# A change to a kernel

A Trainium2 kernel in raw Bass. Each change is traced through the code before it is run; then its result is given, and at the end why.

## The inputs

From the reference program:

~~~python
kernel_name = 'mk_adj_preln_d2_adj_r2_d65c6b'
~~~

The reference program's inputs, by name, type and shape:

~~~text
x: float32 [128, 120, 512]
adj: float32 [120, 120]
L0_gnn_W1: float32 [512, 128]
L0_gnn_b1: float32 [128]
L0_gnn_W2: float32 [128, 512]
L0_gnn_b2: float32 [512]
L0_gnn_g_w: float32 [128, 120]
L0_gnn_g_b: float32 [128]
L0_gnn_th_w: float32 [128, 120]
L0_gnn_th_b: float32 [128]
L0_gnn_ph_w: float32 [128, 120]
L0_gnn_ph_b: float32 [128]
L0_gnn_wo_w: float32 [120, 128]
L0_gnn_wo_b: float32 [120]
L0_gnn_bn_gamma: float32 [120]
L0_gnn_bn_beta: float32 [120]
L0_gnn_bn_mean: float32 [120]
L0_gnn_bn_var: float32 [120]
L1_gnn_bias: float32 [512]
~~~

## The kernel

This version passes the check below. Parts that the changes do not touch are left out, as marked.

~~~python
import concourse.bass as bass
from concourse import mybir
from contextlib import ExitStack
def spectral_attention_mix(
    nc, x, adj, W1, b1, W2, b2, g_w, g_b, th_w, th_b, ph_w, ph_b,
    wo_w, wo_b, bn_gamma, bn_beta, bn_mean, bn_var, l1_bias, out,
):
    F32 = mybir.dt.float32
    ALU = mybir.AluOpType
    ACT = mybir.ActivationFunctionType
    AX = mybir.AxisListType
    B, N, D = x.shape
    H = W1.shape[1]
    C = g_w.shape[0]
    M = D // 2
    KC = D // 128
    MC = M // 128
    NA = N + 1
    EPS = 1e-5
    STEPS = N - 2
    HALF = N // 2
    F = 8
# ... lines 23 to 30 left out
    with ctx:
        def sb(name, shape):
            return ctx.enter_context(nc.sbuf_tensor(name, shape, F32))
        def sem(name):
            return ctx.enter_context(nc.semaphore(name))
        bank = [ctx.enter_context(nc.psum_tensor(f"bank{i}", [128, 512], F32)) for i in range(8)]
        ones = sb("ones", [128, 128])
        ident = sb("ident", [128, 128])
        ident15 = sb("ident15", [128, 128])
        after = sb("after", [128, 2 * N + 1])
        spike = sb("spike", [128, 2 * N + 1])
        below = sb("below", [128, N])
# ... lines 43 to 45 left out
        half = sb("half", [128, 2])
        adj_s = sb("adj_s", [N, N])
        w1_s = sb("w1_s", [128, KC, H])
        w2_s = sb("w2_s", [H, D])
        b2_s = sb("b2_s", [N, D])
        b1_s = sb("b1_s", [H, 1])
# ... lines 52 to 59 left out
        mixW = sb("mixW", [NA, N])
        U = sb("U", [N, N])
# ... lines 62 to 70 stand in the diff
        g_s = sb("g_s", [C, M])
        q_s = sb("q_s", [NA, M])
        Vg = sb("Vg", [128, 2, MC * N])
        p2 = sb("p2", [128, 2, KC, M])
        pT = sb("pT", [128, MC, D])
        mx = sb("mx", [128, 2, KC])
        nmx = sb("nmx", [128, 2, KC])
        rsum = sb("rsum", [128, 2, KC])
        rinv = sb("rinv", [128, 2, KC])
        xp = sb("xp", [N, 2, D])
        hp = sb("hp", [NA, 2, D])
        o2 = sb("o2", [N, 2, D])
        st1 = sb("st1", [N, 2, 6])
# ... lines 84 to 105 stand in the diff
        ne2r = sb("ne2r", [N, N])
        DD = sb("DD", [N, N, 2])
        Dl = sb("Dl", [N, HALF, 2, F])
        Qt = sb("Qt", [N, HALF, 2, F])
        rq = sb("rq", [N, 2, F])
        lam = sb("lam", [N, F])
        cnt = sb("cnt", [N, F])
        spread = sb("spread", [N, F, N])
# ... lines 114 to 123 left out
        S = sb("S", [N, N])
        QT = sb("QT", [N, N])
# ... lines 126 to 131 left out
        const = sem("const")
        v = sem("v")
# ... lines 134 to 146 stand in the diff
        hT_ready = sem("hT_ready")
        P_done = sem("P_done")
        P_ready = sem("P_ready")
        h1_done = sem("h1_done")
        h1_ready = sem("h1_ready")
# ... lines 152 to 170 left out
        st1_done = sem("st1_done")
        mv1_ready = sem("mv1_ready")
        nm1_ready = sem("nm1_ready")
        st2_done = sem("st2_done")
        mv2_ready = sem("mv2_ready")
        nm2_ready = sem("nm2_ready")
# ... lines 177 to 182 left out
        U4 = 4
# ... lines 184 to 186 left out
        class Batch:
            def __init__(self, j, n):
                self.j, self.n = j, n
            def exists(self):
                return self.j is not None or 0 <= self.n < B
            def plus(self, k):
                return Batch(self.j, self.n + k)
            def count(self, times=1, more=0):
                whole = times * (self.n + 1) + more
                return whole if self.j is None else self.j * (U4 * times) + whole
            def turn(self, slots, by=16):
                whole = by * (self.n // slots + 1)
# ... lines 199 to 208 stand in the diff
                for u in range(U4):
                    body(Batch(j, FIRST + u))
# ... lines 211 to 219 stand in the diff
            at = {"base": 0, "n": 0, "i": None, "per": 0}
            def here():
                if at["i"] is None:
                    return at["base"] + at["n"]
                return at["i"] * at["per"] + (at["base"] + at["n"])
            def step(ins):
                at["n"] += 1
                ins.then_inc(v, 1)
            def link(ins):
                step(ins)
                dve.wait_ge(v, here())
            def settle():
                dve.wait_ge(v, here())
            def looped(count, per, body):
                start = at["base"] + at["n"]
                with dve.Fori(0, count) as i:
                    at.update(base=start, n=0, i=i, per=per)
                    body(i)
                    assert at["n"] == per, (at["n"], per)
                at.update(base=start + count * per, n=0, i=None, per=0)
            def ttr(out_, a, b, acc, first=0.0):
                return dve.tensor_tensor_reduce(out=out_, in0=a, in1=b, scale=1.0, scalar=first,
                                                op0=ALU.mult, op1=ALU.add, accum_out=acc)
            def stt(out_, a, s_, b, op0, op1):
                return dve.scalar_tensor_tensor(out=out_, in0=a, scalar=s_, in1=b, op0=op0, op1=op1)
            def c1(k, w=1):
                return sc[:, k:k + w]
            I_N = ident[0:N, 0:N]
# ... lines 248 to 255 stand in the diff
            dve.tensor_scalar(c1(13), nodes[:, 4:5], EPS, None, ALU.add).then_inc(pow_in, 1)
            step(dve.tensor_reduce(c1(4), adj_s[:, :], AX.X, ALU.add))
            dve.wait_ge(pe, 3)
            step(dve.tensor_reduce(c1(5), AT, AX.X, ALU.add))
            step(ttr(junk[:, :], adj_s[:, :], I_N, c1(6)))
            dve.tensor_copy(gwT[:, :], bank[4][0:NA, 0:C])
            step(dve.tensor_copy(phT[:, :], bank[5][0:NA, 0:C]))
            link(dve.tensor_tensor(tb[:, :], adj_s[:, :], AT, op=ALU.add))
            link(dve.tensor_scalar(tb[:, :], tb[:, :], 0.5, None, ALU.mult))
# ... lines 265 to 271 stand in the diff
            link(dve.tensor_tensor(c1(15), nodes[:, 1:2], c1(14), op=ALU.mult))
            step(dve.tensor_scalar(wos[:, :], wo_s[:, :], c1(15), None, ALU.mult))
            link(dve.tensor_tensor(c1(16), nodes[:, 0:1], nodes[:, 3:4], op=ALU.subtract))
            step(stt(IB[:, N:NA], c1(16), c1(15), nodes[:, 2:3], ALU.mult, ALU.add))
# ... lines 276 to 323 stand in the diff
            link(dve.tensor_scalar(ne2[:, :], ne2[:, :], 1e-20, -1.0, ALU.max, ALU.mult))
            link(dve.tensor_copy(ne2r[:, 0:N - 1], ne2[:, 0:N - 1][:, ::-1]))
            STEP, LOW = c1(22), c1(23)
            def sturm_counts():
                step(dve.tensor_tensor(
                    Dl[:, :, :, :].rearrange("p i s f -> p (i s) f"),
                    DD[:, 0:HALF, :].rearrange("p i s -> p (i s)").unsqueeze(2).broadcast_to([N, N, F]),
                    lam[:, :].unsqueeze(1).broadcast_to([N, N, F]), op=ALU.subtract))
                settle()
                link(dve.tensor_copy(Qt[:, 0, :, :], Dl[:, 0, :, :]))
                for i in range(1, HALF):
                    link(dve.reciprocal(rq[:, :, :], Qt[:, i - 1, :, :]))
                    step(stt(Qt[:, i, 0, :], rq[:, 0, :], ne2[:, i - 1:i], Dl[:, i, 0, :], ALU.mult, ALU.add))
                    link(stt(Qt[:, i, 1, :], rq[:, 1, :], ne2[:, N - 1 - i:N - i], Dl[:, i, 1, :], ALU.mult, ALU.add))
                link(dve.reciprocal(rq[:, 0, :], Qt[:, HALF - 1, 0, :]))
                link(stt(Qt[:, HALF - 1, 1, :], rq[:, 0, :], ne2[:, HALF - 1:HALF], Qt[:, HALF - 1, 1, :], ALU.mult, ALU.add))
# ... lines 340 to 343 left out
            link(dve.tensor_tensor(spread[:, :, :], ident[0:N, 0:N].unsqueeze(1).broadcast_to([N, F, N]),
                                   cnt[:, :].unsqueeze(2).broadcast_to([N, F, N]), op=ALU.mult))
            mark['spread'] = here()
# ... lines 347 to 353 stand in the diff
            step(dve.tensor_scalar(LOW, c1(26), GRID, LO, ALU.mult, ALU.add))
            link(dve.memset(STEP, GRID / F))
            def refine(p):
                settle()
                link(dve.tensor_scalar(lam[:, :], fvec[0:N, :], STEP, LOW, ALU.mult, ALU.add))
                sturm_counts()
                link(dve.tensor_scalar(cnt[:, :], cnt[:, :], jcol[0:N, :], 0.0, ALU.is_le, ALU.add, accum_out=c1(24)))
                link(stt(LOW, c1(24), STEP, LOW, ALU.mult, ALU.add))
                step(dve.tensor_scalar(STEP, STEP, 1.0 / F, None, ALU.mult))
# ... lines 363 to 401 left out
            ttr(junk[:, :], z[:, :], z[:, :], c1(18)).then_inc(pow_in, 1)
            dve.wait_ge(powed, 3)
# ... lines 404 to 442 left out
            for k, q in ((2, 0), (6, 2)):
                link(dve.tensor_tensor(c1(33), quarters[:, q:q + 1], quarters[:, q + 1:q + 2], op=ALU.is_ge))
                choose(c1(34), c1(33), cut(10, k - 1), cut(10, k + 1))
                choose(cut(10, k), cut(6, k), cut(7, k), c1(34))
            link(dve.tensor_tensor(c1(33), k7[:, 9, 0:1], k7[:, 9, 1:2], op=ALU.is_ge))
            choose(c1(34), c1(33), cut(10, 2), cut(10, 6))
            choose(c1(35), cut(6, 4), cut(7, 4), c1(34))
            link(dve.tensor_scalar(z[:, :], z[:, :], c1(35), None, ALU.mult))
# ... lines 451 to 457 stand in the diff
            step(dve.tensor_copy(UT0[:, :], bank[3][0:N, 0:N]))
            mark['u0'] = here()
            dve.wait_ge(pe, 9)
            step(stt(NSw[:, :], bank[0][0:N, 0:N], -0.5, ident15[0:N, 0:N], ALU.mult, ALU.add))
            mark['ns'] = here()
            dve.wait_ge(pe, 10)
            step(dve.tensor_copy(U[:, :], bank[1][0:N, 0:N]))
            step(dve.tensor_tensor(UTI[0:N, :], I_N, bank[2][0:N, 0:N], op=ALU.add))
            mark['u'] = here()
# ... lines 467 to 472 left out
            def norm_stats(b, src, st, mv, st_done, mv_ready):
                dve.bn_stats(st[:, b.n % 2, :], src).then_inc(st_done, 1)
                dve.wait_ge(st_done, b.count())
                dve.memset(sc[:, 36:37], 0.0)
                dve.bn_aggr(mv[:, b.n % 2, :], st[:, b.n % 2, :]).then_inc(mv_ready, 1)
            def pool_pairs(b, src, dst, done, pooled, used):
                dve.wait_ge(done, b.count())
                wait(dve, used, b.count(more=-1))
                dve.tensor_reduce(dst[:, :], src[0:C, :].rearrange("p (m two) -> p m two", two=2),
                                  AX.X, ALU.max).then_inc(pooled, 1)
            def row_max(b, k):
# ... lines 484 to 486 left out
                                  AX.X, ALU.max).then_inc(mx_ready, 1)
                dve.wait_ge(mx_ready, b.count(2, k - 1))
# ... lines 489 to 495 stand in the diff
                    dve.reciprocal(rinv[:, s, :], rsum[:, s, :]).then_inc(inv_ready, 1)
                    dve.wait_ge(inv_ready, c.count())
                    for k in range(KC):
                        last = dve.tensor_scalar(p2[:, s, k, :], p2[:, s, k, :], rinv[:, s, k:k + 1], None, ALU.mult)
                    last.then_inc(p_ready2, 1)
                if b.exists():
                    pool_pairs(b, bank[0], phi, phi_done, phi_pooled, q_done)
                    pool_pairs(b, bank[1], g_s, g_done, g_pooled, vg_done)
                if d.exists():
                    s = d.n % 2
                    dve.wait_ge(mix_done, d.count())
# ... lines 507 to 516 stand in the diff
                    norm_stats(c, xp[:, c.n % 2, :], st2, mv2, st2_done, mv2_ready)
                if b.exists():
                    row_max(b, 0)
                if a.exists():
                    dve.wait_ge(x2_done, a.count())
                    dve.tensor_tensor(x2a[0:N, a.n % 4, :], bank[1][0:N, :], b2_s[:, :], op=ALU.add).then_inc(x2_ready, 1)
                if b.exists():
                    row_max(b, 1)
            steps(dve, vector_step)
        @block.sync
        def _(sp):
            def load(dst, src):
                sp.dma_start(dst, src).then_inc(loaded, 16)
# ... lines 530 to 535 left out
            for dst, w, bias in ((gwb, g_w, g_b), (phb, ph_w, ph_b), (thb, th_w, th_b)):
                load(dst[:, 0:N], w)
                load(dst[:, N:NA], column(bias))
            load(w1_s[:, :, :], W1.rearrange("(k p) h -> p k h", p=128))
            load(w2_s[:, :], W2)
            load(b1_s[:, :], column(b1))
            load(b2_s[:, :], b2.partition_broadcast(N))
            for i in range(2):
# ... lines 544 to 549 stand in the diff
                c, d = a.plus(-2), a.plus(-3)
                if d.exists():
                    sp.wait_ge(out_added, d.count())
                    sp.dma_start(d.of(out), o2[:, d.n % 2, :]).then_inc(out_saved[d.n % 2], 16)
                if c.exists() and a.plus(2).exists():
                    sp.wait_ge(xp_ready, c.count())
                    load_x(a.plus(2))
            steps(sp, transfer_step)
            for i in range(2):
                sp.wait_ge(out_saved[i], 16 * (B // 2))
        @block.gpsimd
        def _(pool):
            pool.memset(ones[:, :], 1.0).then_inc(const, 1)
            pool.memset(half[:, 0:1], 0.5).then_inc(const, 1)
            pool.memset(half[:, 1:2], -0.5).then_inc(const, 1)
            pool.memset(mixW[:, :], 1.0).then_inc(const, 1)
# ... lines 566 to 571 stand in the diff
            pool.memset(spike[:, :], 0.0).then_inc(const0, 1)
            pool.memset(below[:, :], 1.0).then_inc(const0, 1)
            pool.wait_ge(const0, 5)
            pool.affine_select(out=ident[:, :], in_=ident[:, :], compare_op=ALU.not_equal, fill=1.0,
                               base=0, pattern=[[-1, 128]], channel_multiplier=1).then_inc(const, 1)
            pool.affine_select(out=ident15[:, :], in_=ident15[:, :], compare_op=ALU.not_equal, fill=1.5,
                               base=0, pattern=[[-1, 128]], channel_multiplier=1).then_inc(const, 1)
            pool.affine_select(out=after[:, :], in_=after[:, :], compare_op=ALU.is_ge, fill=0.0,
                               base=-N - 1, pattern=[[1, 2 * N + 1]], channel_multiplier=0).then_inc(const, 1)
            pool.affine_select(out=spike[:, :], in_=spike[:, :], compare_op=ALU.not_equal, fill=1.0,
                               base=-N - 1, pattern=[[1, 2 * N + 1]], channel_multiplier=0).then_inc(const, 1)
            pool.affine_select(out=below[:, :], in_=below[:, :], compare_op=ALU.is_gt, fill=0.0,
                               base=0, pattern=[[-1, N]], channel_multiplier=1).then_inc(const, 1)
            for dst, first, pattern, mult in ((jcol, 0, [[0, 1]], 1), (grid, 1, [[1, F]], F), (fvec, 1, [[1, F]], 0)):
                pool.iota(dst[:, :], pattern=pattern, base=first, channel_multiplier=mult,
                          allow_small_or_imprecise_dtypes=True).then_inc(const, 1)
            def power(dst, src, e, n, counted):
                pool.wait_ge(pow_in, n)
                pool.tensor_tensor(out=dst, in0=src, in1=half[0:N, e:e + 1], op=ALU.pow).then_inc(counted, 1)
# ... lines 591 to 640 stand in the diff
                        wait(act, r_done, c.count(more=-1))
                        act.activation(pT[:, m, :], bank[4 + m][:, :], ACT.Copy).then_inc(pT_ready, 1)
                if b.exists():
                    act.wait_ge(q_done, b.count())
                    wait(act, f_done, b.count(2, -2))
# ... lines 646 to 661 stand in the diff
                        if k % 2 == 0:
                            act.wait_ge(nmax_ready, b.count(2, k // 2 - 1))
                        ins = act.activation(p2[:, s, k, :], bank[4 + k // 2][:, k % 2 * M:(k % 2 + 1) * M], ACT.Exp,
                                             bias=nmx[:, s, k:k + 1], accum_out=rsum[:, s, k:k + 1])
                        if k % 2:
                            ins.then_inc(exp_done, 1)
                if c.exists():
                    wait(act, mix_done, c.count(more=-2))
                    normalised(c, hp[0:N, c.n % 2, :], xp[:, c.n % 2, :], ln2, nm2_ready, hp_ready)
            steps(act, scalar_step)
        @block.tensor
        def _(te):
            def mm(dst, lhsT, rhs):
                return te.matmul(dst, lhsT, rhs, start=True, stop=True)
            te.wait_ge(const, CONSTS)
            te.wait_ge(loaded, 16 * LOADS)
            te.transpose(bank[0][0:N, 0:N], adj_s[:, :], ident[0:N, 0:N]).then_inc(pe, 1)
            te.transpose(bank[4][0:NA, 0:C], gwb[:, :], ident[:, :]).then_inc(pe, 1)
# ... lines 680 to 705 stand in the diff
            te.wait_ge(v, mark['u0'])
            mm(bank[0][0:N, 0:N], U0[:, :], U0[:, :]).then_inc(pe, 1)
            te.wait_ge(v, mark['ns'])
            mm(bank[1][0:N, 0:N], UT0[:, :], NSw[:, :])
            mm(bank[2][0:N, 0:N], NSw[:, :], UT0[:, :]).then_inc(pe, 1)
            te.wait_ge(v, mark['u'])
            mm(bank[3][0:NA, 0:N], IB[:, :], UTI[0:N, :])
            mm(bank[0][0:C, 0:N], wos[:, :], UTI[0:N, :]).then_inc(pe, 1)
# ... lines 714 to 725 stand in the diff
                    mm(bank[1][0:C, :], gwT[:, :], x2a[:, b.n % 4, :]).then_inc(g_done, 1)
                if d.exists():
                    te.wait_ge(hp_ready, d.count())
                    wait(te, out_added, d.count(more=-1))
                    mm(bank[7][0:N, :], mixW[:, :], hp[:, d.n % 2, :]).then_inc(mix_done, 1)
                if c.exists():
                    te.wait_ge(p_ready2, c.count())
                    for m in range(MC):
                        for k in range(KC):
                            last = te.transpose(bank[4 + m][:, k * 128:(k + 1) * 128],
                                                p2[:, c.n % 2, k, m * 128:(m + 1) * 128], ident[:, :])
                        last.then_inc(pT_done, 1)
                if b.exists():
                    te.wait_ge(phi_pooled, b.count())
                    mm(bank[6][0:NA, 0:M], thb[:, :], phi[:, :]).then_inc(q_done, 1)
                    te.wait_ge(g_pooled, b.count())
                    wait(te, xp_ready, c.count(more=-1))
# ... lines 743 to 753 stand in the diff
                    for m in range(MC):
                        te.wait_ge(pT_ready, c.count(2, m - 1))
                        last = te.matmul(bank[3][0:N, :], Vg[:, c.n % 2, m * N:(m + 1) * N], pT[:, m, :], start=False, stop=m == MC - 1)
# ... lines 757 to 763 stand in the diff
                    last.then_inc(f_done, 1)
                if b.exists():
                    te.wait_ge(q_ready, b.count())
                    scores(0)
                if a.exists():
                    te.wait_ge(h1_ready, a.count())
# ... lines 770 to 776 stand in the diff
_OUTS = [((128, 120, 512), 'float32')]
# ... lines 778 to 794 left out
~~~

## The check

Each version is built for the chip and then run in the instruction-level simulator with its race detector on. The run must end, and the outputs must be finite and agree with the reference within bounds. A version can fail by a data race, a semaphore race, a deadlock, NaN or inf, wrong values, a read of memory that it has not written, or a refusal by the build. The simulator fills memory that was never written with NaN and refuses most reads of bytes that still belong to an earlier tile.

## Change 1, to the kernel above

~~~diff
--- before.py
+++ after.py
@@ -62,9 +62,11 @@
         UTI = sb("UTI", [NA, N])
         VT = sb("VT", [C, N])
         x4 = sb("x4", [N, 4, D])
+        xl = sb("xl", [N, 2, D])
         h2 = sb("h2", [N, 2, D])
-        hT = sb("hT", [128, KC * N])
-        P_s = sb("P_s", [N, H])
+        hT = sb("hT", [128, 2, KC * N])
+        P_all = sb("P_all", [N, B * H])
+        P_s = sb("P_s", [N, 2, H])
         h1T = sb("h1T", [H, N])
         x2a = sb("x2a", [NA, 4, D])
         phi = sb("phi", [C, M])
@@ -84,22 +86,30 @@
         st2 = sb("st2", [N, 2, 6])
         mv1 = sb("mv1", [N, 2, 2])
         mv2 = sb("mv2", [N, 2, 2])
-        ln1 = sb("ln1", [N, 2, 4])
+        ln1 = sb("ln1", [N, 2, 5])
+        sums = sb("sums", [N, 2, 2])
+        perD = sb("perD", [128, 2])
         ln2 = sb("ln2", [N, 2, 4])
         eps = sb("eps", [128, 1])
         neg1 = sb("neg1", [128, 1])
         A = sb("A", [N, N])
-        Q = sb("Q", [N, N])
         onehot = sb("onehot", [N, 2, N])
         masks = sb("masks", [N, 2, 2, N])
-        ar = sb("ar", [N, N])
+        ar = sb("ar", [N, 2, N])
+        lap = sb("lap", [N, N])
+        rn = sb("rn", [N, N])
         ub = sb("ub", [N, N])
+        r1 = sb("r1", [N, N])
+        c10 = sb("c10", [N, 2])
+        junk4 = sb("junk4", [N, N])
+        junk2 = sb("junk2", [N, N])
+        junk3 = sb("junk3", [N, N])
         tb = sb("tb", [N, N])
         junk = sb("junk", [N, N])
         A1 = sb("A1", [N, N])
         sc = sb("sc", [N, 40])
         acol = sb("acol", [N, 1])
-        ucol = sb("ucol", [N, 1])
+        ucol = sb("ucol", [N, 2])
         Db = sb("Db", [N, N])
         Eb = sb("Eb", [N, N])
         ne2 = sb("ne2", [N, N])
@@ -134,13 +144,25 @@
         pe = sem("pe")
         powed = sem("powed")
         pow_in = sem("pow_in")
-        row_ready = sem("row_ready")
         hot_ready = sem("hot_ready")
         a_ready = sem("a_ready")
         norm2_ready = sem("norm2_ready")
         norm_ready = sem("norm_ready")
+        p_ready = sem("p_ready")
         u_ready = sem("u_ready")
-        p_ready = sem("p_ready")
+        qu_done = sem("qu_done")
+        Q_ready = sem("Q_ready")
+        row0_done = sem("row0_done")
+        t_done = sem("t_done")
+        sum_ready = sem("sum_ready")
+        mean_ready = sem("mean_ready")
+        ssq_ready = sem("ssq_ready")
+        r1_ready = sem("r1_ready")
+        r1_done = sem("r1_done")
+        masks_ready = sem("masks_ready")
+        acol_ready = sem("acol_ready")
+        P_kept = sem("P_kept")
+        xl_loaded = [sem(f"xl_loaded{i}") for i in range(2)]
         x_loaded = [sem(f"x_loaded{i}") for i in range(4)]
         h_ready = sem("h_ready")
         hT_done = sem("hT_done")
@@ -199,10 +221,12 @@
                 return whole if self.j is None else self.j * (U4 // slots * by) + whole
             def of(self, a):
                 return a[self.n] if self.j is None else a[bass.ds(self.j * U4 + self.n, 1)].rearrange("a n d -> (a n) d")
+        def arrived(t, s):
+            return (t - s) * 8 + 16
         def wait(eng, event, value):
             if not isinstance(value, int) or value > 0:
                 eng.wait_ge(event, value)
-        def steps(eng, body, first=-1):
+        def steps(eng, body, first=0):
             for s in range(first, FIRST):
                 body(Batch(None, s))
             with eng.Fori(0, TURNS) as j:
@@ -211,9 +235,9 @@
             for s in range(AFTER, LAST):
                 body(Batch(None, s))
         block = ctx.enter_context(nc.Block())
-        CONSTS = 15
+        CONSTS = 17
         LOADS = 19
-        HH = 19
+        HH = 21
         mark = {}
         @block.vector
         def _(dve):
@@ -248,8 +272,7 @@
             AT = bank[0][0:N, 0:N]
             dve.wait_ge(const, CONSTS)
             dve.wait_ge(loaded, 16 * LOADS)
-            dve.memset(Eb[:, N - 1:N], 0.0)
-            dve.tensor_copy(Q[:, :], I_N)
+            dve.tensor_copy(QT[:, :], I_N)
             dve.memset(ra[:, :], 0.0)
             dve.memset(rb[:, :], 0.0)
             step(dve.tensor_tensor(mixW[0:N, :], adj_s[:, :], adj_s[:, :], op=ALU.mult))
@@ -265,7 +288,7 @@
             link(dve.tensor_tensor(c1(7), c1(4), c1(5), op=ALU.add))
             dve.tensor_tensor(c1(8), c1(7), c1(6), op=ALU.subtract).then_inc(pow_in, 1)
             dve.wait_ge(pow_in, 2)
-            link(stt(ar[:, :], I_N, c1(8), tb[:, :], ALU.mult, ALU.subtract))
+            link(stt(lap[:, :], I_N, c1(8), tb[:, :], ALU.mult, ALU.subtract))
             dve.wait_ge(powed, 2)
             link(dve.tensor_scalar(junk[:, :], I_N, c1(9), None, ALU.mult))
             mark['diag'] = here()
@@ -276,48 +299,80 @@
             step(dve.tensor_copy(IB[:, 0:N], I_N))
             dve.wait_ge(pe, 4)
             settle()
-            stt(A[:, :], ar[:, :], c1(9), bank[1][0:N, 0:N], ALU.mult, ALU.mult).then_inc(a_ready, 1)
+            stt(A[:, :], lap[:, :], c1(9), bank[1][0:N, 0:N], ALU.mult, ALU.mult).then_inc(a_ready, 1)
             dve.wait_ge(a_ready, 1)
+            def take_row(k, s, src):
+                dve.wait_ge(masks_ready, k + 1)
+                link(dve.tensor_tensor(ar[:, s, :], src, masks[:, s, 0, :], op=ALU.mult))
+                ttr(junk[:, :], ar[:, s, :], ar[:, s, :], c1(s), 1e-30).then_inc(norm2_ready, 1)
+                ttr(junk2[:, :], ar[:, s, :], I_N, acol[:, :]).then_inc(acol_ready, 1)
+            def update_Q(k, s, first=False):
+                if not first:
+                    dve.wait_ge(Q_ready, k)
+                dve.wait_ge(qu_done, k + 1)
+                stt(QT[:, :], bank[1][0:N, 0:N], c10[:, s:s + 1], QT[:, :], ALU.mult, ALU.add).then_inc(Q_ready, 1)
+            def reflect(k, s, first):
+                Aa, a, u = bank[3][0:N, 0:N], ar[:, s, :], ub[:, :]
+                alpha = ar[:, s, bass.ds(k + 1, 1)]
+                settle()
+                step(dve.tensor_scalar(c1(2), alpha, 0.0, 2.0, ALU.is_ge, ALU.mult))
+                settle()
+                dve.wait_ge(p_ready, k + 1)
+                step(ttr(junk3[:, :], Aa, a, c1(6)))
+                step(dve.tensor_scalar(c1(22), Aa[:, bass.ds(k + 1, 1)], 2.0, None, ALU.mult))
+                dve.wait_ge(norm_ready, k + 1)
+                link(stt(c1(3), c1(2), -1.0, c1(5), ALU.add, ALU.mult))
+                dve.wait_ge(r1_ready, k + 1)
+                step(stt(c1(4), alpha, c1(3), c1(s), ALU.mult, ALU.add))
+                step(stt(c1(23), r1[:, bass.ds(k + 1, 1)], c1(3), c1(22), ALU.mult, ALU.add))
+                pair = here()
+                step(stt(u, masks[:, s, 1, :], c1(3), a, ALU.mult, ALU.add))
+                dve.wait_ge(v, pair)
+                step(dve.reciprocal(c1(7), c1(4)))
+                step(stt(c1(24), c1(23), c1(3), c1(6), ALU.mult, ALU.add))
+                pair = here()
+                step(stt(tb[:, :], r1[:, :], c1(3), Aa, ALU.mult, ALU.add))
+                stt(ucol[:, s:s + 1], onehot[:, 1 - s, 0:1], c1(3), acol[:, :], ALU.mult, ALU.add).then_inc(u_ready, 1)
+                dve.wait_ge(v, pair)
+                link(dve.tensor_scalar(c1(8), c1(24), c1(7), 0.5, ALU.mult, ALU.mult))
+                step(stt(tb[:, :], u, c1(8), tb[:, :], ALU.mult, ALU.subtract))
+                step(dve.tensor_scalar(c1(9), ub[:, bass.ds(k + 1, 1)], c1(7), None, ALU.mult))
+                settle()
+                step(stt(rn[:, :], tb[:, :], c1(9), r1[:, :], ALU.mult, ALU.add))
+                step(dve.tensor_scalar(c1(10), tb[:, bass.ds(k + 1, 1)], c1(7), None, ALU.mult))
+                settle()
+                step(stt(rn[:, :], u, c1(10), rn[:, :], ALU.mult, ALU.add))
+                step(ttr(junk4[:, :], tb[:, :], I_N, c1(11)))
+                settle()
+                take_row(k + 1, 1 - s, rn[:, :])
+                dve.wait_ge(u_ready, k + 1)
+                step(dve.tensor_scalar(c10[:, s:s + 1], ucol[:, s:s + 1], c1(7), -1.0, ALU.mult, ALU.mult))
+                step(dve.tensor_scalar(c1(12), c1(11), c1(7), None, ALU.mult))
+                settle()
+                link(stt(A1[:, :], tb[:, :], c10[:, s:s + 1], A[:, :], ALU.mult, ALU.subtract))
+                stt(A[:, :], u, c1(12), A1[:, :], ALU.mult, ALU.subtract).then_inc(a_ready, 1)
+                if not first:
+                    update_Q(k - 1, 1 - s, isinstance(k, int))
+            dve.wait_ge(row0_done, 1)
+            take_row(0, 0, bank[0][0:N, 0:N])
+            reflect(0, 0, True)
+            reflect(1, 1, False)
             start = at["base"] + at["n"]
-            with dve.Fori(0, STEPS, 2) as i:
-                at.update(base=start, n=0, i=i, per=HH)
+            with dve.Fori(2, STEPS - 1, 2) as i:
                 for s in range(2):
-                    at["base"], at["n"] = start + s * HH, 0
-                    R = bank[s][0:N, 0:N]
-                    k = i + s
-                    dve.wait_ge(row_ready, k + 1)
-                    link(dve.tensor_tensor(ar[:, :], R, masks[:, s, 0, :], op=ALU.mult))
-                    ttr(junk[:, :], ar[:, :], ar[:, :], c1(0), 1e-30).then_inc(norm2_ready, 1)
-                    step(dve.tensor_copy(Db[:, bass.ds(k, 1)], R[:, bass.ds(k, 1)]))
-                    step(dve.tensor_tensor(acol[:, :], bank[s][0:N, N:N + 1], below[0:N, bass.ds(k, 1)], op=ALU.mult))
-                    link(dve.tensor_scalar(c1(2), ar[:, bass.ds(k + 1, 1)], 0.0, 2.0, ALU.is_ge, ALU.mult))
-                    dve.wait_ge(norm_ready, k + 1)
-                    link(stt(c1(3), c1(2), -1.0, c1(1), ALU.add, ALU.mult))
-                    stt(ucol[:, :], ident[0:N, bass.ds(k + 1, 1)], c1(3), acol[:, :], ALU.mult, ALU.add).then_inc(u_ready, 1)
-                    step(stt(ub[:, :], masks[:, s, 1, :], c1(3), ar[:, :], ALU.mult, ALU.add))
-                    step(dve.tensor_scalar(Eb[:, bass.ds(k, 1)], c1(3), -1.0, None, ALU.mult))
-                    link(stt(c1(4), ar[:, bass.ds(k + 1, 1)], c1(3), c1(0), ALU.mult, ALU.add))
-                    link(dve.reciprocal(c1(5), c1(4)))
-                    dve.wait_ge(u_ready, k + 1)
-                    step(dve.tensor_scalar(c1(10), ucol[:, :], c1(5), None, ALU.mult))
-                    dve.wait_ge(p_ready, k + 1)
-                    P = bank[2][0:N, 0:N]
-                    link(ttr(junk[:, :], P, ub[:, :], c1(6)))
-                    link(dve.tensor_scalar(c1(7), c1(6), c1(5), 0.5, ALU.mult, ALU.mult))
-                    step(stt(c1(11), ucol[:, :], c1(7), bank[3][0:N, 0:1], ALU.mult, ALU.subtract))
-                    link(stt(tb[:, :], ub[:, :], c1(7), P, ALU.mult, ALU.subtract))
-                    step(dve.tensor_scalar(c1(12), c1(11), c1(5), None, ALU.mult))
-                    link(stt(A1[:, :], tb[:, :], c1(10), A[:, :], ALU.mult, ALU.add))
-                    stt(A[:, :], ub[:, :], c1(12), A1[:, :], ALU.mult, ALU.add).then_inc(a_ready, 1)
-                    link(ttr(junk[:, :], Q[:, :], ub[:, :], c1(20)))
-                    link(dve.tensor_scalar(c1(21), c1(20), c1(5), -1.0, ALU.mult, ALU.mult))
-                    step(stt(Q[:, :], ub[:, :], c1(21), Q[:, :], ALU.mult, ALU.add))
+                    at.update(base=start + (s - 2) * HH, n=0, i=i, per=HH)
+                    reflect(i + s, s, False)
                     assert at["n"] == HH, at["n"]
-            at.update(base=start + STEPS * HH, n=0, i=None, per=0)
-            dve.wait_ge(row_ready, N)
-            step(dve.tensor_copy(Db[:, N - 2:N - 1], bank[0][0:N, N - 2:N - 1]))
-            step(dve.tensor_copy(Db[:, N - 1:N], bank[1][0:N, N - 1:N]))
-            link(dve.tensor_copy(Eb[:, N - 2:N - 1], bank[0][0:N, N - 1:N]))
+            at.update(base=start + (STEPS - 2) * HH, n=0, i=None, per=0)
+            settle()
+            update_Q(STEPS - 1, 1)
+            dve.wait_ge(a_ready, STEPS + 1)
+            step(dve.tensor_tensor(tb[:, :], A[:, :], I_N, op=ALU.mult))
+            step(dve.tensor_tensor(rn[:, :], A[:, :], ident[0:N, 1:N + 1], op=ALU.mult))
+            mark['tridiagonal'] = here()
+            dve.wait_ge(t_done, 1)
+            step(dve.tensor_copy(Db[:, :], bank[6][0:N, 0:N]))
+            link(dve.tensor_copy(Eb[:, :], bank[7][0:N, 0:N]))
             step(dve.tensor_copy(DD[:, :, 0], Db[:, :]))
             step(dve.tensor_copy(DD[:, :, 1], Db[:, ::-1]))
             link(dve.tensor_tensor(ne2[:, :], Eb[:, :], Eb[:, :], op=ALU.mult))
@@ -347,7 +402,7 @@
             for s in range(2):
                 dve.wait_ge(pe, 5 + s)
                 step(dve.tensor_scalar(spread[:, s * F // 2:(s + 1) * F // 2, :],
-                                       bank[4 + s][0:N, 0:F * N // 2].rearrange("p (f n) -> p f n", f=F // 2),
+                                       bank[6 + s][0:N, 0:F * N // 2].rearrange("p (f n) -> p f n", f=F // 2),
                                        jcol[0:N, :], 0.0, ALU.is_le, ALU.add, accum_out=c1(24 + s)))
             settle()
             link(dve.tensor_tensor(c1(26), c1(24), c1(25), op=ALU.add))
@@ -451,7 +506,6 @@
             mark['z'] = here()
             dve.wait_ge(pe, 7)
             step(dve.tensor_copy(S[:, :], bank[0][0:N, 0:N]))
-            step(dve.tensor_copy(QT[:, :], bank[1][0:N, 0:N]))
             mark['s'] = here()
             dve.wait_ge(pe, 8)
             step(dve.tensor_copy(U0[:, :], bank[2][0:N, 0:N]))
@@ -489,7 +543,7 @@
                 dve.tensor_scalar(nmx[:, s, 2 * k:2 * k + 2], mx[:, s, 2 * k:2 * k + 2], -1.0, None,
                                   ALU.mult).then_inc(nmax_ready, 1)
             def vector_step(a):
-                b, c, d, n = a.plus(-1), a.plus(-2), a.plus(-3), a.plus(1)
+                b, c, d = a.plus(-1), a.plus(-2), a.plus(-3)
                 if c.exists():
                     s = c.n % 2
                     dve.wait_ge(exp_done, c.count(2))
@@ -507,10 +561,8 @@
                     if d.j is not None or d.n >= 2:
                         dve.wait_ge(out_saved[s], d.plus(-2).turn(2))
                     dve.tensor_tensor(o2[:, s, :], bank[7][0:N, :], xp[:, s, :], op=ALU.add).then_inc(out_added, 1)
-                if n.exists():
-                    dve.wait_ge(x_loaded[n.n % 4], n.turn(4))
-                    norm_stats(n, x4[:, n.n % 4, :], st1, mv1, st1_done, mv1_ready)
                 if c.exists():
+                    dve.wait_ge(x_loaded[c.n % 4], c.turn(4))
                     dve.wait_ge(r_done, c.count())
                     dve.tensor_tensor(xp[:, c.n % 2, :], bank[3][0:N, :], x4[:, c.n % 4, :], op=ALU.add).then_inc(xp_ready, 1)
                     dve.wait_ge(xp_ready, c.count())
@@ -544,6 +596,12 @@
                 load(hp[N:NA, i, :], l1_bias.rearrange("(a n) -> a n", a=1))
             def load_x(b):
                 sp.dma_start(x4[:, b.n % 4, :], b.of(x)).then_inc(x_loaded[b.n % 4], 16)
+            for t in range(2):
+                sp.dma_start(xl[:, t, :], x[t]).then_inc(xl_loaded[t], 16)
+            with sp.Fori(2, B - 1, 2) as i:
+                for s in range(2):
+                    sp.wait_ge(h_ready, i + s - 1)
+                    sp.dma_start(xl[:, s, :], x[bass.ds(i + s, 1)].rearrange("a n d -> (a n) d")).then_inc(xl_loaded[s], 16)
             for i in range(4):
                 load_x(Batch(None, i))
             def transfer_step(a):
@@ -566,6 +624,8 @@
             pool.memset(x2a[:, :, :], 1.0).then_inc(const, 1)
             pool.memset(eps[:, :], EPS).then_inc(const, 1)
             pool.memset(neg1[:, :], -1.0).then_inc(const, 1)
+            pool.memset(perD[:, 0:1], 1.0 / D).then_inc(const, 1)
+            pool.memset(perD[:, 1:2], -1.0 / D).then_inc(const, 1)
             pool.memset(ident[:, :], 0.0).then_inc(const0, 1)
             pool.memset(ident15[:, :], 0.0).then_inc(const0, 1)
             pool.memset(after[:, :], 1.0).then_inc(const0, 1)
@@ -591,50 +651,115 @@
             pool.wait_ge(const, CONSTS)
             power(sc[:, 14:15], sc[:, 13:14], 1, 1, powed)
             power(sc[:, 9:10], sc[:, 8:9], 1, 2, powed)
-            with pool.Fori(0, STEPS) as i:
-                pool.wait_ge(norm2_ready, i + 1)
-                pool.tensor_tensor(out=sc[:, 1:2], in0=sc[:, 0:1], in1=half[0:N, 0:1], op=ALU.pow).then_inc(norm_ready, 1)
-            power(sc[:, 19:20], sc[:, 18:19], 1, 3, powed)
-            def norm_factors(b, mv, ln, mv_ready, nm_ready):
-                s = b.n % 2
-                pool.wait_ge(mv_ready, b.count())
+            def factors(s, n, mv, ln, nm_ready, nth):
                 pool.tensor_tensor(out=ln[:, s, 3:4], in0=mv[:, s, 0:1], in1=neg1[0:N, :], op=ALU.mult)
                 pool.tensor_tensor(out=ln[:, s, 0:1], in0=mv[:, s, 1:2], in1=eps[0:N, :], op=ALU.add).then_inc(nm_ready, 1)
-                pool.wait_ge(nm_ready, b.count(3, -2))
+                pool.wait_ge(nm_ready, nth(1))
                 pool.tensor_tensor(out=ln[:, s, 1:2], in0=ln[:, s, 0:1], in1=half[0:N, 1:2], op=ALU.pow).then_inc(nm_ready, 1)
-                pool.wait_ge(nm_ready, b.count(3, -1))
+                pool.wait_ge(nm_ready, nth(2))
                 pool.tensor_tensor(out=ln[:, s, 2:3], in0=ln[:, s, 3:4], in1=ln[:, s, 1:2], op=ALU.mult).then_inc(nm_ready, 1)
+            def root_and_factors(t, s):
+                pool.wait_ge(norm2_ready, t + 1)
+                pool.tensor_tensor(out=sc[:, 5:6], in0=sc[:, s:s + 1], in1=half[0:N, 0:1], op=ALU.pow).then_inc(norm_ready, 1)
+                batch_factors(t, s)
+            def batch_factors(t, s):
+                pool.wait_ge(sum_ready, t + 1)
+                pool.tensor_tensor(out=ln1[:, s, 3:4], in0=sums[:, s, 0:1], in1=perD[0:N, 1:2], op=ALU.mult).then_inc(mean_ready, 1)
+                pool.wait_ge(ssq_ready, t + 1)
+                pool.tensor_tensor(out=ln1[:, s, 0:1], in0=sums[:, s, 1:2], in1=perD[0:N, 0:1], op=ALU.mult).then_inc(nm1_ready, 1)
+                pool.wait_ge(nm1_ready, t * 4 + 1)
+                pool.tensor_tensor(out=ln1[:, s, 4:5], in0=ln1[:, s, 0:1], in1=eps[0:N, :], op=ALU.add).then_inc(nm1_ready, 1)
+                pool.wait_ge(nm1_ready, t * 4 + 2)
+                pool.tensor_tensor(out=ln1[:, s, 1:2], in0=ln1[:, s, 4:5], in1=half[0:N, 1:2], op=ALU.pow).then_inc(nm1_ready, 1)
+                pool.wait_ge(nm1_ready, t * 4 + 3)
+                pool.tensor_tensor(out=ln1[:, s, 2:3], in0=ln1[:, s, 3:4], in1=ln1[:, s, 1:2], op=ALU.mult).then_inc(nm1_ready, 1)
+            for t in range(2):
+                root_and_factors(t, t)
+            with pool.Fori(2, STEPS - 1, 2) as i:
+                for s in range(2):
+                    root_and_factors(i + s, s)
+            with pool.Fori(STEPS, B - 1, 2) as i:
+                for s in range(2):
+                    batch_factors(i + s, s)
+            power(sc[:, 19:20], sc[:, 18:19], 1, 3, powed)
             def factors_step(a):
-                if a.plus(1).exists():
-                    norm_factors(a.plus(1), mv1, ln1, mv1_ready, nm1_ready)
-                if a.plus(-2).exists():
-                    norm_factors(a.plus(-2), mv2, ln2, mv2_ready, nm2_ready)
+                c = a.plus(-2)
+                if c.exists():
+                    pool.wait_ge(mv2_ready, c.count())
+                    factors(c.n % 2, c, mv2, ln2, nm2_ready, lambda k: c.count(3, k - 3))
             steps(pool, factors_step)
         @block.scalar
         def _(act):
             act.preload_act_table(ACT.Exp)
             act.wait_ge(const, CONSTS)
-            def selectors(k, s):
+            def select_row(k, s):
+                act.activation(onehot[:, s, :], ident[0:N, bass.ds(k, 1)].broadcast_to([N, N]), ACT.Copy).then_inc(hot_ready, 1)
+            def select_entries(k, s):
                 act.activation(masks[:, s, 0, :], after[0:N, bass.ds(N - k, N)], ACT.Copy)
-                act.activation(masks[:, s, 1, :], spike[0:N, bass.ds(N - k, N)], ACT.Copy)
-                act.activation(onehot[:, s, :], ident[0:N, bass.ds(k, 1)].broadcast_to([N, N]), ACT.Copy).then_inc(hot_ready, 1)
+                act.activation(masks[:, s, 1, :], spike[0:N, bass.ds(N - k, N)], ACT.Copy).then_inc(masks_ready, 1)
+            def next_row(k):
+                act.wait_ge(r1_done, k + 1)
+                act.activation(r1[:, :], bank[2][0:N, 0:N], ACT.Copy).then_inc(r1_ready, 1)
+            def sum_batch(t, s):
+                act.wait_ge(xl_loaded[s], arrived(t, s))
+                act.activation(h2[:, s, :], xl[:, s, :], ACT.Copy, accum_out=sums[:, s, 0:1]).then_inc(sum_ready, 1)
+            def sum_squares(t, s):
+                act.wait_ge(mean_ready, t + 1)
+                act.activation(h2[:, s, :], xl[:, s, :], ACT.Square, bias=ln1[:, s, 3:4],
+                               accum_out=sums[:, s, 1:2]).then_inc(ssq_ready, 1)
+            def keep_product(t, s):
+                act.wait_ge(P_done, t + 1)
+                act.activation(P_all[:, bass.ds(t * H, H)], bank[5][0:N, 0:H], ACT.Copy).then_inc(P_kept, 1)
+            def keep_transpose(t, s):
+                act.wait_ge(hT_done, t + 1)
+                act.activation(hT[:, s, :], bank[4][:, 0:KC * N], ACT.Copy).then_inc(hT_ready, 1)
+            def normalise(t, s):
+                act.wait_ge(nm1_ready, t * 4 + 4)
+                act.activation(h2[:, s, :], xl[:, s, :], ACT.Relu, bias=ln1[:, s, 2:3], scale=ln1[:, s, 1:2]).then_inc(h_ready, 1)
+            def beside_step(k, s, product, transpose):
+                next_row(k)
+                select_row(k + 2, s)
+                if transpose:
+                    keep_transpose(k - 1, 1 - s)
+                sum_batch(k, s)
+                if product:
+                    keep_product(k - 2, s)
+                sum_squares(k, s)
+                act.wait_ge(u_ready, k + 1)
+                select_entries(k + 2, s)
+                normalise(k, s)
             for k in range(2):
-                selectors(k, k)
-            with act.Fori(2, N, 2) as i:
+                select_row(k, k)
+                select_entries(k, k)
+            beside_step(0, 0, False, False)
+            beside_step(1, 1, False, True)
+            with act.Fori(2, STEPS - 1, 2) as i:
                 for s in range(2):
-                    act.wait_ge(a_ready, i + s)
-                    selectors(i + s, s)
+                    beside_step(i + s, s, True, True)
+            with act.Fori(STEPS, B - 1, 2) as i:
+                for s in range(2):
+                    keep_transpose(i + s - 1, 1 - s)
+                    sum_batch(i + s, s)
+                    keep_product(i + s - 2, s)
+                    sum_squares(i + s, s)
+                    normalise(i + s, s)
+            keep_transpose(B - 1, 1)
+            keep_product(B - 2, 0)
+            keep_product(B - 1, 1)
             act.wait_ge(loaded, 16 * LOADS)
             def normalised(b, dst, src, ln, nm_ready, ready):
                 s = b.n % 2
                 act.wait_ge(nm_ready, b.count(3))
                 act.activation(dst, src, ACT.Relu, bias=ln[:, s, 2:3], scale=ln[:, s, 1:2]).then_inc(ready, 1)
+            def take_product(a):
+                if a.exists():
+                    wait(act, h1_done, a.count(more=-2))
+                    at = a.n * H if a.j is None else a.j * (U4 * H) + a.n * H
+                    act.activation(P_s[:, a.n % 2, :], P_all[:, bass.ds(at, H)], ACT.Copy).then_inc(P_ready, 1)
+            act.wait_ge(P_kept, B)
+            take_product(Batch(None, 0))
             def scalar_step(a):
                 b, c, n = a.plus(-1), a.plus(-2), a.plus(1)
-                if a.exists():
-                    act.wait_ge(hT_done, a.count())
-                    wait(act, P_done, a.count(more=-1))
-                    act.activation(hT[:, :], bank[2][:, 0:KC * N], ACT.Copy).then_inc(hT_ready, 1)
                 if c.exists():
                     for m in range(MC):
                         act.wait_ge(pT_done, c.count(2, m - 1))
@@ -646,16 +771,11 @@
                     act.activation(q_s[:, :], bank[6][0:NA, 0:M], ACT.Copy).then_inc(q_ready, 1)
                     act.wait_ge(vg_done, b.count())
                     act.activation(Vg[:, b.n % 2, :], bank[3][:, 0:MC * N], ACT.Copy).then_inc(vg_ready, 1)
-                if a.exists():
-                    act.wait_ge(P_done, a.count())
-                    wait(act, h1_done, a.count(more=-1))
-                    act.activation(P_s[:, :], bank[2][0:N, 0:H], ACT.Copy).then_inc(P_ready, 1)
-                if n.exists():
-                    normalised(n, h2[:, n.n % 2, :], x4[:, n.n % 4, :], ln1, nm1_ready, h_ready)
+                take_product(n)
                 if a.exists():
                     act.wait_ge(h1_done, a.count())
                     wait(act, x2_done, a.count(more=-1))
-                    act.activation(h1T[:, :], bank[2][0:H, H:H + N], ACT.Relu, bias=b1_s[:, :]).then_inc(h1_ready, 1)
+                    act.activation(h1T[:, :], bank[2][0:H, 0:N], ACT.Relu, bias=b1_s[:, :]).then_inc(h1_ready, 1)
                 if b.exists():
                     s = b.n % 2
                     for k in range(KC):
@@ -680,26 +800,57 @@
             te.transpose(bank[5][0:NA, 0:C], phb[:, :], ident[:, :]).then_inc(pe, 1)
             te.wait_ge(v, mark['diag'])
             mm(bank[1][0:N, 0:N], ones[0:N, 0:N], junk[:, :]).then_inc(pe, 1)
-            with te.Fori(0, STEPS, 2) as i:
+            def reflect(k, s, last):
+                te.wait_ge(acol_ready, k + 1)
+                te.wait_ge(a_ready, k + 1)
+                mm(bank[3][0:N, 0:N], acol[:, 0:1].broadcast_to([N, N]), A[:, :]).then_inc(p_ready, 1)
+                te.wait_ge(hot_ready, k + 2)
+                mm(bank[2][0:N, 0:N], onehot[:, 1 - s, :], A[:, :]).then_inc(r1_done, 1)
+                if last:
+                    rotate(k - 1, 1 - s, isinstance(k, int))
+            def rotate(k, s, first=False):
+                te.wait_ge(u_ready, k + 1)
+                if not first:
+                    te.wait_ge(Q_ready, k)
+                mm(bank[1][0:N, 0:N], ucol[:, s:s + 1].broadcast_to([N, N]), QT[:, :]).then_inc(qu_done, 1)
+            def product(t, s):
+                te.wait_ge(hT_ready, t + 1)
+                for k in range(KC):
+                    last = te.matmul(bank[5][0:N, 0:H], hT[:, s, k * N:(k + 1) * N], w1_s[:, k, :], start=k == 0, stop=k == KC - 1)
+                last.then_inc(P_done, 1)
+            def transpose(t, s):
+                te.wait_ge(h_ready, t + 1)
+                for k in range(KC):
+                    last = te.transpose(bank[4][:, k * N:(k + 1) * N], h2[:, s, k * 128:(k + 1) * 128], ident[0:N, 0:N])
+                last.then_inc(hT_done, 1)
+            te.wait_ge(hot_ready, 1)
+            te.wait_ge(a_ready, 1)
+            mm(bank[0][0:N, 0:N], onehot[:, 0, :], A[:, :]).then_inc(row0_done, 1)
+            reflect(0, 0, False)
+            reflect(1, 1, True)
+            transpose(0, 0)
+            with te.Fori(2, STEPS - 1, 2) as i:
                 for s in range(2):
-                    te.wait_ge(hot_ready, i + s + 1)
-                    te.wait_ge(a_ready, i + s + 1)
-                    mm(bank[s][0:N, 0:N], onehot[:, s, :], A[:, :])
-                    mm(bank[s][0:N, N:N + 1], A[:, :], onehot[:, s, 0:1]).then_inc(row_ready, 1)
-                    te.wait_ge(u_ready, i + s + 1)
-                    mm(bank[2][0:N, 0:N], ucol[:, 0:1].broadcast_to([N, N]), A[:, :])
-                    mm(bank[3][0:N, 0:1], A[:, :], ucol[:, 0:1]).then_inc(p_ready, 1)
-            te.wait_ge(hot_ready, N)
-            te.wait_ge(a_ready, STEPS + 1)
-            for s in range(2):
-                mm(bank[s][0:N, 0:N], onehot[:, s, :], A[:, :]).then_inc(row_ready, 1)
+                    reflect(i + s, s, True)
+                    transpose(i + s - 1, 1 - s)
+                    product(i + s - 2, s)
+            rotate(STEPS - 1, 1)
+            te.wait_ge(v, mark['tridiagonal'])
+            mm(bank[6][0:N, 0:N], ones[0:N, 0:N], tb[:, :])
+            mm(bank[7][0:N, 0:N], ones[0:N, 0:N], rn[:, :]).then_inc(t_done, 1)
+            with te.Fori(STEPS, B - 1, 2) as i:
+                for s in range(2):
+                    transpose(i + s - 1, 1 - s)
+                    product(i + s - 2, s)
+            transpose(B - 1, 1)
+            product(B - 2, 0)
+            product(B - 1, 1)
             te.wait_ge(v, mark['spread'])
             for s in range(2):
-                mm(bank[4 + s][0:N, 0:F * N // 2], ones[0:N, 0:N],
+                mm(bank[6 + s][0:N, 0:F * N // 2], ones[0:N, 0:N],
                    spread[:, s * F // 2:(s + 1) * F // 2, :]).then_inc(pe, 1)
             te.wait_ge(v, mark['z'])
-            te.transpose(bank[0][0:N, 0:N], z[:, :], ident[0:N, 0:N])
-            te.transpose(bank[1][0:N, 0:N], Q[:, :], ident[0:N, 0:N]).then_inc(pe, 1)
+            te.transpose(bank[0][0:N, 0:N], z[:, :], ident[0:N, 0:N]).then_inc(pe, 1)
             te.wait_ge(v, mark['s'])
             mm(bank[2][0:N, 0:N], QT[:, :], S[:, :])
             mm(bank[3][0:N, 0:N], S[:, :], QT[:, :]).then_inc(pe, 1)
@@ -714,12 +865,6 @@
             te.wait_ge(v, mark['weights'])
             def tensor_step(a):
                 b, c, d = a.plus(-1), a.plus(-2), a.plus(-3)
-                if a.exists():
-                    te.wait_ge(h_ready, a.count())
-                    wait(te, h1_ready, a.count(more=-1))
-                    for k in range(KC):
-                        last = te.transpose(bank[2][:, k * N:(k + 1) * N], h2[:, a.n % 2, k * 128:(k + 1) * 128], ident[0:N, 0:N])
-                    last.then_inc(hT_done, 1)
                 if b.exists():
                     te.wait_ge(x2_ready, b.count())
                     mm(bank[0][0:C, :], phT[:, :], x2a[:, b.n % 4, :]).then_inc(phi_done, 1)
@@ -743,11 +888,6 @@
                     for m in range(MC):
                         last = mm(bank[3][:, m * N:(m + 1) * N], g_s[:, m * 128:(m + 1) * 128], VT[:, :])
                     last.then_inc(vg_done, 1)
-                if a.exists():
-                    te.wait_ge(hT_ready, a.count())
-                    for k in range(KC):
-                        last = te.matmul(bank[2][0:N, 0:H], hT[:, k * N:(k + 1) * N], w1_s[:, k, :], start=k == 0, stop=k == KC - 1)
-                    last.then_inc(P_done, 1)
                 if c.exists():
                     te.wait_ge(vg_ready, (b if b.exists() else c).count())
                     te.matmul(bank[3][0:N, :], UTI[:, :], x2a[:, c.n % 4, :], start=True, stop=False)
@@ -757,7 +897,7 @@
                     last.then_inc(r_done, 1)
                 if a.exists():
                     te.wait_ge(P_ready, a.count())
-                    mm(bank[2][0:H, H:H + N], P_s[:, :], U[:, :]).then_inc(h1_done, 1)
+                    mm(bank[2][0:H, 0:N], P_s[:, a.n % 2, :], U[:, :]).then_inc(h1_done, 1)
                 def scores(k):
                     for l in range(2 * k, 2 * k + 2):
                         last = mm(bank[4 + k][:, l % 2 * M:(l % 2 + 1) * M], x2a[:, b.n % 4, l * 128:(l + 1) * 128], q_s[:, :])
@@ -770,7 +910,7 @@
                     mm(bank[1][0:N, :], h1T[:, :], w2_s[:, :]).then_inc(x2_done, 1)
                 if b.exists():
                     scores(1)
-            steps(te, tensor_step, 0)
+            steps(te, tensor_step)
 _INS = ['x', 'adj', 'L0_gnn_W1', 'L0_gnn_b1', 'L0_gnn_W2', 'L0_gnn_b2', 'L0_gnn_g_w', 'L0_gnn_g_b', 'L0_gnn_th_w',
         'L0_gnn_th_b', 'L0_gnn_ph_w', 'L0_gnn_ph_b', 'L0_gnn_wo_w', 'L0_gnn_wo_b', 'L0_gnn_bn_gamma',
         'L0_gnn_bn_beta', 'L0_gnn_bn_mean', 'L0_gnn_bn_var', 'L1_gnn_bias']
~~~

### Trace

1. The diff, hunk by hunk.
- Buffers: adds `xl`, `P_all`, `sums`, `perD`, `lap`, `rn`, `r1`, `c10` and three junk tiles. `hT`, `P_s`, `ar` and `ucol` gain two slots, `ln1` a fifth column. `Q` goes.
- Semaphores: `row_ready` goes, many come, and `CONSTS` is 17, `HH` 21.
- `steps` starts at 0.
- DVE: `QT` is updated directly. `take_row`, `update_Q` and `reflect` use banks 0, 1 and 3 and `r1`. Db/Eb come from banks 6 and 7, and the spread results also move there. `norm_stats(n)` leaves the step.
- SP: loads `xl`.
- Pool: two memsets, then root plus batch factors.
- ACT: `beside_step`, a second loop, a tail, `take_product`.
- PE: `reflect`, `rotate`, `transpose` (bank 4), `product` (bank 5), a second loop, a tail. The main step loses its `h2` transposes and first product.

2. Sizes. The output is (128, 120, 512), so B=128, N=120, D=512, KC=4 and STEPS=118. `ident[0:N, 1:N+1]` ends at column 121 of 128. Bank 4 takes 480 of 512 columns. CONSTS rises by 2 for the two `perD` memsets.

3. Does `HH` match? In `reflect`, the steps are c2, c6, c22, c3, c4, c23, u, c7, c24, tb, c8, tb, c9, rn, c10, rn, c11: 17. `take_row` links once: 18. Then `c10[s]`, c12 and A1 make 21. With `base=start+(s-2)*HH` and i=2, the count starts at start. After i=116, s=1 it is start+116·21, as the later update says.

4. Is the algebra right? u = a + c3·e. P = Aa + c3·r1 and u'Au = c6 + c3(c22 + c3·r1[k+1]), which c23 and c24 form. A1 is negated by `c10` and the subtract, and `A = u*c12 - A1` undoes it. `QT += c10*(u'QT)` is H·QT, the transpose of Q·H. This holds.

5. DVE hazards in `reflect`. The first `pair` covers c4 and c23 before c7 and c24; the second covers u, c7 and c24 before c8. `acol` is read by PE at k and rewritten in `take_row(k+1)` after `wait_ge(p_ready, k + 1)`. PE's reads of A finish before A is rewritten, because DVE waited `p_ready` and `r1_ready`, the latter following `r1_done`.

6. Selectors. PE at k waits `hot_ready, k + 2`. Two initial rows plus one per `beside_step` give k+2 before step k, so k=0 needs 2, k=2 needs 4 and k=117 needs 119, each available. `select_row(k+2, s)` overwrites row k after `r1_done` k+1, behind PE's last read of that slot. `masks_ready` at `take_row(118)` needs 119: two plus steps 0 to 116. `select_entries` follows `u_ready` k+1, after the mask reads.

7. Q path. `rotate(k)` waits `Q_ready, k`, so bank 1 and QT are free. The `isinstance` test makes k=1 in Python the first trip. DVE at k waits `qu_done` k before `ucol[1-s]` is rewritten at k+1. The last is `rotate(117)` with `update_Q(117)`. `a_ready` reaches 119 = STEPS+1.

8. Does start-up lock? ACT step 0 needs r1_done 1, the first `xl` load, mean_ready 1, u_ready 1 and nm1_ready 4, none of which needs ACT's later work. ACT step 1 waits hT_done 1; PE gives it after `reflect(1)`, needing hot_ready 3 and a_ready 2. Both arrive. In the second phase, `keep_transpose(117)` waits for PE past `mark['tridiagonal']`; DVE reaches that with QT update 117 alone. No cycle appears.

9. Batch input. For t=2, SP waits h_ready 1 and ACT waits (2-0)·8+16=32 on slot 0: the second load. h2[s] is overwritten by `sum_batch(t)` after `keep_transpose(t-1)` has seen hT_done t, so transpose t-2 is done. `ln1[:, s, 1:2]` is rewritten after ssq_ready t+1, behind `normalise(t-2)`.

10. Is bank 4 free at `transpose(t)`? It waits h_ready t+1; `normalise(t)` follows `keep_transpose(t-1)` on ACT's in-order queue. At t=127 the last loop trip runs `keep_transpose(126)` before `normalise(127)`. Free.

11. Is bank 5 free at `product(t)`? Its only own wait is `te.wait_ge(hT_ready, t + 1)`. The previous product is read by `keep_product(t-1)`. In a middle trip, t=50, PE first runs `transpose(51)`, which waits h_ready 52. `normalise(51)` follows `keep_product(49)`, so that read is covered by the intervening transpose, not by `hT_ready`.

12. The tail lacks that transpose. PE runs `transpose(127)`, `product(126)`, `product(127)`. `transpose(127)` sees h_ready 128, which covers `keep_product(125)`, so `product(126)` is safe. `product(127)` then waits only hT_ready 128. ACT's tail runs `keep_transpose(127)`, which raises hT_ready to 128, and only afterwards `keep_product(126)`, waiting P_done 127 and reading bank 5. After P_done 127 and hT_ready 128, PE's `start=True` matmul into `bank[5][0:N, 0:H]` and ACT's copy of the same bytes can both run.

13. Could another semaphore close this? `P_kept` is raised by `keep_product`, but the only printed waiter is ACT itself, `act.wait_ge(P_kept, B)`. No PE instruction between the two products waits for it. PE queue order orders the two products, not ACT's read. The Trainium skill's PSUM page states that a TensorE write and a ScalarE read on one bank and quadrant together raise a collision; here even the bytes coincide. P(126) might be overwritten before it is kept.

14. Remaining places. The main step's `P_s` slot n%2 is rewritten after h1_done n-1, past its reader n-2. Bank 2 for h1 is free because PE waited h1_ready of the previous batch before x2. `x4` is still guarded by `x_loaded` before xp. The lines defining FIRST, AFTER and LAST are left out.

15. Weighing: recurrence, counts and steady-state waits hold. The unordered pair is in the tail: `product(127)` writing bank 5 against `keep_product(126)` reading it. Both become eligible at about the same moment, with nothing ordering them on any schedule. The forecast is a data race.

Verdict before the run: it fails with a data race (chance of passing: 6 in 100).

### Result

The version failed with a data race.

~~~text
PsumBankConflict: PSUM bank conflict (core 0): Activation READ(bank5) and the earlier PE WRITE(bank5) both use PSUM bank 5, partitions 0-31, and nothing orders them: the earlier instruction is PE instruction #1385 and engine Activation is only synchronized with PE instructions through #1381.
Prior Instruction I-3592 :  PE Matmult out=[dt.float32@bank5_set:[[512, 120], [1, 128]]] in=[dt.float32@w1_s_set+384:[[512, 128], [1, 128]], dt.float32@hT_set+840:[[960, 128], [1, 120]]] start_tensor_calc=False stop_tensor_calc=True tile_size=(128, 128) tile_position=(0, 0)  update:S[P_done]++1
Current Instruction I-3081 : ACT Activation wait:S[P_done]>=127 out=[dt.float32@P_all_set+16128:[[16384, 120], [1, 128]]] in=[dt.float32@bank5_set:[[512, 120], [1, 128]], 0, 1, 0] func=ActivationFunctionType.Copy  update:S[P_kept]++1
~~~

## Trying a fix

Step 12 found it. PE #1385, reading `hT_set+840` (slot 1, k=3), is `product(127)`'s last matmul; the ACT read, `P_done>=127` into `P_all_set+16128` (126·128), is `keep_product(126)`. #1381 ends `product(126)`. PE must wait for 127 kept copies before the final product.

~~~diff
--- before.py
+++ after.py
@@ -845,4 +845,5 @@
             transpose(B - 1, 1)
             product(B - 2, 0)
+            te.wait_ge(P_kept, B - 1)
             product(B - 1, 1)
             te.wait_ge(v, mark['spread'])
~~~

`P_kept` reaches 127 when `keep_product(126)` completes, so the final product now follows that read. The copy itself needs only `P_done` 127 and earlier transposes, so no cycle forms. The increment to 128 needs `product(127)`, which comes after the new wait, so it cannot race. The loop products remain covered by `h_ready`. The main remaining risk is a fault later in the run, in the eigenvalue search or the main steps, which the race may have hidden. Chance of passing: 85 in 100.

The patched version passed the check.

The run confirms the cure; the patched version was not run on a chip. The wait orders the final product after batch 126's copy and adds no wait inside the loops. It gives up the overlap of `product(127)` with that copy, which was the fault itself, and keeps the whole change. The feared later fault did not appear.

## Why change 1 failed

The deciding rule, from the code: a semaphore orders only what precedes its increment, and the last `hT_ready` increment precedes ACT's read. Before the change, the product shared bank 2 with the transposes, whose wait on the previous batch's `h1_ready` followed ACT's copy into `P_s`.

A chip could be harmed, depending on timing: the Trainium skill's PSUM page says that an overlap in time raises `PSUM_COLLISION` and that the colliding reader mostly gets wrong data, and a completed overwrite would store batch 127's product as batch 126's.

The trace in hindsight. Steps 11 to 13 decided it and hold: the loops are covered by the intervening transpose, the tail is not, and no PE wait on `P_kept` closed the gap. Step 10's finding that bank 4 is free fits the code and the pass of the patched version, which adds no wait there. Step 14 left FIRST, AFTER and LAST open, since their lines are left out. Step 8's finding of no lock agrees with the patched version's run to the end.

To carry over. When a producer that reuses one buffer relies on a neighbouring operation's wait to cover the previous reader, check the unrolled tail, where that neighbour may no longer stand between the last two writes. Match each write with a wait on an increment that comes after the previous read: the reader's own, or one of a later instruction ordered behind it, as `h_ready` is in the loops.
